# A change to a kernel

A Trainium2 kernel in raw Bass. Each change is traced through the code before it is run; then its result is given, and at the end why.

## The inputs

From the reference program:

~~~python
kernel_name = 'mk_decoder_postln_d1_seqx_r4_5c9d6a'
~~~

The reference program's inputs, by name, type and shape:

~~~text
x: float32 [16, 256, 256]
ctx_1024: float32 [16, 77, 256]
L0_attn_W_qkv: float32 [256, 768]
L0_attn_W_out: float32 [256, 256]
L0_xattn_Wq: float32 [256, 256]
L0_xattn_bq: float32 [256]
L0_xattn_Wk: float32 [256, 256]
L0_xattn_bk: float32 [256]
L0_xattn_Wv: float32 [256, 256]
L0_xattn_bv: float32 [256]
L0_xattn_Wo: float32 [256, 256]
L0_xattn_bo: float32 [256]
L0_ffn_router_w: float32 [256, 14]
L0_ffn_w1: float32 [14, 256, 512]
L0_ffn_b1: float32 [14, 512]
L0_ffn_w2: float32 [14, 512, 256]
L0_ffn_b2: float32 [14, 256]
~~~

## The kernel

This version passes the check below. Parts that the changes do not touch are left out, as marked.

~~~python
from contextlib import ExitStack
import concourse.bass as bass
import numpy as np
from concourse import mybir
P = 128
F32 = mybir.dt.float32
U32 = mybir.dt.uint32
I32 = mybir.dt.int32
ALU = mybir.AluOpType
ACT = mybir.ActivationFunctionType
AX = mybir.AxisListType.X
EPS = 1e-5
class Signal:
    def __init__(self, sem, per, unit=1):
        self.sem, self.per, self.unit = sem, per, unit
# ... lines 16 to 18 left out
def wait(eng, sig, b, k=None):
    if isinstance(b, int) and b < 0:
        return
    eng.wait_ge(sig.sem, sig.at(b, k))
def decoder_layer(nc, x, ctx_in, w_qkv, w_out, wq, bq, wk, bk, wv, bv, wo, bo, router_w, w1, b1, w2, b2, out):
    B, S, D = x.shape
    K2 = ctx_in.shape[1]
    E, _, F = w1.shape
    H = 16
    DH = D // H
# ... lines 29 to 31 left out
    KC = D // P
    FC = F // P
    HH = H // KC
    NT = B * S // P
    TPB = S // P
    NTILE = NT + E - 1
    LIST = B * S
    LIST_ROWS = E * LIST + (E - 1) * P
    RW = 64
    SCALE = float(DH) ** -0.5
# ... lines 42 to 48 left out
    with ExitStack() as top:
        def alloc(stack, name, shape, dt=F32):
            return stack.enter_context(nc.sbuf_tensor(name, shape, dt))
        def psum(name, shape):
            return top.enter_context(nc.psum_tensor(name, shape, F32))
        def signal(name, per, unit=1):
            return Signal(top.enter_context(nc.semaphore(name)), per, unit)
        ps_s = psum("ps_s", [P, 2, 512])
        ps_t = psum("ps_t", [P, 2, 512])
        ps_m = psum("ps_m", [P, 2, 512])
        ps_or = psum("ps_or", [P, 2, 512])
        ps_o, ps_r = ps_or[:, 0, :], ps_or[:, 1, :]
        w1s = alloc(top, "w1s", [P, E, KC, F])
        w2s = alloc(top, "w2s", [P, E, FC, D])
        logits = alloc(top, "logits", [P, TPB, E])
        lmax = alloc(top, "lmax", [P, TPB])
        ldif = alloc(top, "ldif", [P, TPB, E])
        lexp = alloc(top, "lexp", [P, TPB, E])
        lsum = alloc(top, "lsum", [P, TPB])
        ismax = alloc(top, "ismax", [P, TPB, E])
        best = alloc(top, "best", [P, TPB])
        onehot = alloc(top, "onehot", [P, RW])
        before = alloc(top, "before", [P, RW])
        rank = alloc(top, "rank", [P, TPB, E])
        place = alloc(top, "place", [P, TPB])
        place_i = alloc(top, "place_i", [P, TPB], U32)
        member = alloc(top, "member", [P, TPB, 2])
        batch_step = alloc(top, "batch_step", [P, TPB])
# ... lines 77 to 83 stand in the diff
        eps = alloc(top, "eps", [P, 1])
        neg_half = alloc(top, "neg_half", [P, 1])
        with ExitStack() as part1:
            def sb1(name, shape, dt=F32):
                return alloc(part1, name, shape, dt)
            wqkv_s = sb1("wqkv_s", [P, KC, 3 * D])
            wout_s = sb1("wout_s", [P, KC, D])
            wT = sb1("wT", [P, 4, KC, D])
            router_s = sb1("router_s", [P, KC, RW])
            bq_s = sb1("bq_s", [P, KC])
            bk_s = sb1("bk_s", [P, KC])
            bv_s = sb1("bv_s", [P, KC])
            bo_s = sb1("bo_s", [P, D])
            kmask = sb1("kmask", [P, HH])
            vmask = sb1("vmask", [P, CH, 64])
            xs = sb1("xs", [P, TPB, D])
            xres = sb1("xres", [P, TPB, D])
# ... lines 101 to 105 left out
            vA = sb1("vA", [P, NSEG, D])
# ... lines 107 to 113 left out
            oTa = sb1("oTa", [P, KC, S])
            oTx = sb1("oTx", [P, KC, S])
            sum1 = sb1("sum1", [P, D])
            sum2 = sb1("sum2", [P, D])
            sum1b = sb1("sum1b", [P, D])
            sum2b = sb1("sum2b", [P, D])
# ... lines 120 to 123 left out
            x1 = sb1("x1", [P, TPB, D])
            x1r = sb1("x1r", [P, TPB, D])
            x1T = sb1("x1T", [P, KC, S])
            qxT = sb1("qxT", [P, KC, S])
            ctx_s = sb1("ctx_s", [P, D])
# ... lines 129 to 132 left out
            x2s = sb1("x2s", [P, TPB, D])
            x2T = sb1("x2T", [P, KC, S])
        fill = x2T[:].rearrange("p c s -> p (c s)")
# ... lines 136 to 138 left out
        with ExitStack() as part2:
            def sb2(name, shape, dt=F32):
                return alloc(part2, name, shape, dt)
            t_i = sb2("t_i", [P, E], I32)
            n_e = sb2("n_e", [P, E])
# ... lines 144 to 157 stand in the diff
            xg = sb2("xg", [P, XR, D])
            xgT = sb2("xgT", [P, 2, D])
            hs = sb2("hs", [P, 2, F])
            hT = sb2("hT", [P, 2, FC, P])
            b2r = sb2("b2r", [P, XR, D])
            yb = sb2("yb", [P, 2, D])
            ys = sb2("ys", [P, 2, D])
            st3 = sb2("st3", [P, 2, 6])
            mv3 = sb2("mv3", [P, 2, 2])
            ve3 = sb2("ve3", [P, 2])
            rs3 = sb2("rs3", [P, 2])
# ... lines 169 to 175 stand in the diff
        wT_drained = signal("wT_drained", 1)
        bo_ready = signal("bo_ready", 1)
        carried = signal("carried", 1)
        x_loaded = signal("x_loaded", 1, 16)
        xres_loaded = signal("xres_loaded", 1, 16)
        ctx_loaded = signal("ctx_loaded", 1, 16)
        experts_loaded = signal("experts_loaded", 2, 16)
        x2_stored = [signal(f"x2_stored{t}", 1, 16) for t in range(TPB)]
# ... lines 184 to 201 left out
        kblk_made = signal("kblk_made", 1)
        kxblk_made = signal("kxblk_made", 1)
        x1r_made = signal("x1r_made", 1)
# ... lines 205 to 208 left out
        ln_done = {n: signal(f"ln_done{n}", 2) for n in (1, 2)}
        STAGES = ("max", "less_max", "is_max", "weigh", "first", "count", "onehot", "count_tile", "gate_sum", "gate",
                  "pick", "place")
        routed = signal("routed", len(STAGES))
        gate_exp_done = signal("gate_exp_done", 1)
# ... lines 214 to 220 stand in the diff
        dve2 = signal("dve2", 1)
# ... lines 222 to 228 stand in the diff
        gathered = [signal(f"gathered{m}", 1, 16) for m in range(XR)]
        b2_loaded = [signal(f"b2_loaded{m}", 1, 16) for m in range(XR)]
        slots_loaded = [signal(f"slots_loaded{m}", 1, 16) for m in range(XR)]
        stored = [signal(f"stored{m}", 1, 16) for m in range(XR)]
        def wait_ring(eng, ring, g, m, behind=0):
            wait(eng, ring[(m - behind) % XR], g + (m - behind) // XR)
        def exists(b):
            return not isinstance(b, int) or 0 <= b < B
# ... lines 237 to 253 left out
        LAST_LAG = 4
        FIRST_FULL = LAST_LAG + 1
# ... lines 256 to 265 left out
        def unit_before(n, i, by):
            for back in range(by, 24, by):
# ... lines 268 to 271 left out
        def wait_for(eng, signals, event):
            if event is not None:
                wait(eng, signals[event[0]], event[2], event[1])
        def bank_of(n):
            return ps_m[:, n % 2, 0:256]
# ... lines 277 to 284 left out
                    n, job, k, lag = jobs.pop(0)
                    if exists(i - lag):
                        yield what, (n, job, k, i - lag)
        block = top.enter_context(nc.Block())
        out_rows = out.rearrange("b s d -> (b s) d")
# ... lines 290 to 296 stand in the diff
                one(j, j // XR, j % XR)
            with eng.Fori(first // XR, last // XR) as g:
                for m in range(XR):
# ... lines 300 to 307 stand in the diff
            for i in range(B, B + LAST_LAG):
                iteration(eng, i)
        def settled(eng):
            eng.sem_inc(carried.sem, 1)
        def sp_iteration(sp, i):
            p, a, c, z = i, i - 1, i - 2, i - 3
            if exists(a):
                wait(sp, taken["oa"], a - 1, 1)
                sp.dma_start(xres[:], x_tiles(a)).then_inc(xres_loaded.sem, 16)
                wait(sp, computed["ctxT"], a - 1)
                sp.dma_start(ctx_s[0:K2, :], row_of(ctx_in, a)).then_inc(ctx_loaded.sem, 16)
            if exists(z):
                wait(sp, ln_done[2], z, 0)
                sp.dma_start(x2_tile(z, 0), x2s[:, 0, :]).then_inc(x2_stored[0].sem, 16)
                wait(sp, ln_done[2], z, 1)
                sp.dma_start(x2_tile(z, 1), x2s[:, 1, :]).then_inc(x2_stored[1].sem, 16)
            if not isinstance(i, int) or i < B - 1:
                wait(sp, computed["xT"], p)
                sp.dma_start(xs[:], x_tiles(p + 1)).then_inc(x_loaded.sem, 16)
        def row_of(t, b):
            if isinstance(b, int):
                return t[b]
            return t[bass.ds(b, 1)].rearrange("a s d -> (a s) d")
        def x_tiles(b):
            return row_of(x, b).rearrange("(t p) d -> p t d", p=P)
        def x2_tile(b, t):
            v = x2_dram.rearrange("(b t p) d -> b t p d", t=TPB, p=P)
            if isinstance(b, int):
                return v[b, t]
            return v[bass.ds(b, 1), t].rearrange("a p d -> (a p) d")
        def load_experts(sp, e):
            if isinstance(e, int):
                d1, d2, s1, s2 = w1s[:, e], w2s[:, e], w1[e], w2[e]
            else:
                d1 = w1s[:, bass.ds(e, 1)].rearrange("p a c f -> p (a c) f")
                d2 = w2s[:, bass.ds(e, 1)].rearrange("p a c f -> p (a c) f")
                s1 = w1[bass.ds(e, 1)].rearrange("a d f -> (a d) f")
                s2 = w2[bass.ds(e, 1)].rearrange("a d f -> (a d) f")
            sp.dma_start(d1, s1.rearrange("(c p) f -> p c f", p=P)).then_inc(experts_loaded.sem, 16)
            sp.dma_start(d2, s2.rearrange("(c p) d -> p c d", p=P)).then_inc(experts_loaded.sem, 16)
        @block.sync
        def _(sp):
# ... lines 350 to 371 stand in the diff
                if i < early:
                    load_experts(sp, i)
            with sp.Fori(FIRST_FULL, B - 1) as i:
                sp_iteration(sp, i)
# ... lines 376 to 382 stand in the diff
                row = sp.value_load(row_i[0:1, j:j + 1] if isinstance(j, int) else row_i[0:1, bass.ds(j, 1)],
                                    min_val=0, max_val=LIST_ROWS - P)
                dst = slots[:, j] if isinstance(j, int) else slots[:, bass.ds(j, 1)].rearrange("p a c -> p (a c)")
                wait_ring(sp, slots_loaded, g, m, XR)
                with nc.allow_non_contiguous_dma("a token's number and weight"):
                    sp.dma_start(dst, lists[bass.ds(row, P), :]).then_inc(slots_loaded[m].sem, 16)
            def one(j, g, m):
                if not isinstance(j, int) or j + 2 < NTILE:
                    slots_load(j + 2, g + (m + 2) // XR, (m + 2) % XR)
                e = sp.value_load(e_i[0:1, j:j + 1] if isinstance(j, int) else e_i[0:1, bass.ds(j, 1)],
                                  min_val=0, max_val=E - 1)
                wait(sp, f["bias_added"], j - XR)
                src = b2[bass.ds(e, 1), :].to_broadcast([P, D])
                sp.dma_start(b2r[:, m, :], src).then_inc(b2_loaded[m].sem, 16)
            slots_load(0, 0, 0)
            slots_load(1, 0, 1)
            for_tiles(sp, one, 0)
        def transpose(dst, src):
            return nc.tensor.transpose(dst, src, ident[:])
        def pe_scores(pe, n, i):
# ... lines 403 to 406 left out
            if kind == "a":
                wait(pe, taken["q"], b)
                wait(pe, kblk_made, b)
                for h in range(KC):
                    last = nc.tensor.matmul(ps_s[:, h, :], qT[:, h, k * SEG:(k + 1) * SEG],
                                            kblk[:, h, k].rearrange("p h k -> p (h k)"), start=True, stop=True)
            else:
                wait(pe, taken["qx"], b)
                wait(pe, kxblk_made, b)
                t, h = k // 2, k % 2
                for q in range(2):
                    last = nc.tensor.matmul(ps_s[:, q, 0:4 * K2], qxT[:, h, t * P:(t + 1) * P],
# ... lines 419 to 463 left out
        def pe_job(pe, n, job, k, b, i):
            dst = bank_of(n)
# ... lines 466 to 471 left out
            if job == "xT":
                wait(pe, x_loaded, b)
# ... lines 474 to 483 left out
            elif job == "ctxT":
                wait(pe, ctx_loaded, b)
# ... lines 486 to 499 left out
            elif job == "oa":
                wait(pe, norm_done["a"], b, k)
                last = project(lambda c: oTa[:, c, cols], lambda c: wout_s[:, c, :])
            elif job == "qx":
                wait(pe, taken["x1T"], b)
                last = project(lambda c: wT[:, 0, c, cols], lambda c: x1T[:, c, :])
            elif job == "kx":
                wait(pe, taken["ctxT"], b)
                for h in range(KC):
                    last = project(lambda c: wT[:, 1, c, h * P:(h + 1) * P],
                                   lambda c: ctxT3[:, c].rearrange("p r k -> p (r k)")[:, 0:P], dst[:, h * P:], P)
            elif job == "vx":
                wait(pe, taken["ctxT"], b)
                for m, ch in enumerate(range(2 * k, min(2 * k + 2, CH))):
                    off = ch * P % K2
                    last = project(
                        lambda c: ctxT3[:, c].rearrange("p r k -> p (r k)")[:, off:off + P],
                        lambda c: wT[:, 2, c].rearrange("p (h j) -> p h j", h=KC)[:, :, 32 * G0[ch]:32 * G0[ch] + 64],
                        dst[:, m * P:], P)
            elif job == "ox":
                wait(pe, norm_done["x"], b, 2 * k + 1)
                last = project(lambda c: oTx[:, c, cols], lambda c: wT[:, 3, c, :])
            elif job == "rt":
                wait(pe, taken["x2T"], b)
                for t in range(TPB):
                    last = project(lambda c: x2T[:, c, t * P:(t + 1) * P], lambda c: router_s[:, c, :],
                                   dst[:, t * RW:], RW)
            elif job == "rk":
                wait(pe, routed, b, STAGES.index("count_tile"))
                nc.tensor.matmul(dst[:, 0:RW], tri[:], onehot[:], start=True, stop=False)
                last = nc.tensor.matmul(dst[:, 0:RW], ones[:], before[:], start=False, stop=True)
            last.then_inc(computed[job].sem, 1)
        def pe_iteration(pe, i):
            for s in range(6):
                for what, job in step_of(PE_ORDER[s], s, i):
                    if what == "scores":
                        pe_scores(pe, s, i)
                    elif what == "probT":
                        pe_probT(pe, s - 1, i)
                    elif what == "attend":
                        pe_attend(pe, s - 2, i)
                    else:
# ... lines 542 to 567 stand in the diff
                wait(pe, f["xgT_copied"], j - 2)
                for c in range(KC):
                    last = transpose(ps_or[:, m % 2, c * P:(c + 1) * P], xg[:, m, c * P:(c + 1) * P])
                last.then_inc(f["xgT_done"].sem, 1)
            def expert_of(j):
                return pe.value_load(e_i[0:1, j:j + 1] if isinstance(j, int) else e_i[0:1, bass.ds(j, 1)],
# ... lines 574 to 579 stand in the diff
                        last = transpose(ps_t[:, (m - 1) % 2, c * P:(c + 1) * P],
# ... lines 581 to 603 stand in the diff
            for_tiles(pe, one, 1)
        def act_probT(act, n, i):
            kind, k, b, par = unit_at(n, i)
            if not exists(b):
                return
            wait(act, pT_done[kind], b, k)
            wait_for(act, pv_done, unit_before(n, i, 2))
            if kind == "a":
                last = nc.scalar.copy(probT[:, par, :], ps_t[:].rearrange("p b n -> p (b n)"))
            else:
                nc.scalar.copy(probT[:, par, 0:512], ps_t[:, 0, :])
                last = nc.scalar.copy(probT[0:LASTROWS, par, 512:640], ps_t[0:LASTROWS, 1, 0:P])
            last.then_inc(pT_copied[kind].sem, 1)
        def act_spread(act, n, i):
# ... lines 618 to 623 left out
            nc.scalar.copy(rden_s[:, par, 0:heads],
                           rden[:, par, 0:heads, None].to_broadcast([P, heads, DH])).then_inc(
                               spread_done[kind].sem, 1)
        def act_rden(act, n, i):
# ... lines 628 to 633 left out
            nc.scalar.copy(r_s[:, 0:width], ps_r[:, 0:width]).then_inc(r_copied[kind].sem, 1)
# ... lines 635 to 642 left out
        def act_take(act, n, job, k, b):
            src = bank_of(n)
# ... lines 645 to 647 left out
            if job == "xT":
# ... lines 649 to 652 left out
                dst = xkT[:, :, k].rearrange("p c w (r o k) -> p c w r o k", o=2, k=8)
# ... lines 654 to 660 left out
            elif job == "k":
                wait(act, kblk_made, b - 1)
                last = nc.scalar.copy(kT[:].rearrange("p c s k -> p (c s k)"), src)
            elif job == "v":
                wait(act, pv_done["a"], b - 1)
                dst = vA[:, k, :].rearrange("p (g o d) -> p g o d", o=2, d=DH)
# ... lines 667 to 673 left out
            elif job == "ctxT":
                wait(act, computed["kx"], b - 1)
                wait(act, computed["vx"], b - 1)
                for c in range(KC):
                    last = nc.scalar.copy(ctxT3[:, c], pair[:, c, None, 0:K2].to_broadcast([P, 3, K2]))
            elif job == "kx":
                wait(act, kxblk_made, b - 1)
                for c in range(KC):
                    last = nc.scalar.activation(kxT[:, c, :], pair[:, c, 0:K2], ACT.Identity, bias=bk_s[:, c:c + 1])
            elif job == "qx":
                wait(act, sc_done["x"], b - 1)
                last = nc.scalar.activation(qxT[:, k, :], src, ACT.Identity, bias=bq_s[:, k:k + 1])
            elif job == "x2T":
                wait(act, computed["rt"], b - 1)
                last = nc.scalar.copy(x2T[:, :, cols], pair)
            elif job == "rt":
                wait(act, routed, b - 1, STAGES.index("is_max"))
                last = nc.scalar.copy(logits[:], src[:, 0:TPB * RW].rearrange("p (t e) -> p t e", t=TPB)[:, :, 0:E])
            last.then_inc(taken[job].sem, 1)
        BY_DVE = ("oa", "ox", "vx", "rk")
        def act_gate_exp(act, b):
            if not exists(b):
                return
            wait(act, routed, b, STAGES.index("less_max"))
            wait(act, routed, b - 1, STAGES.index("gate_sum"))
            nc.scalar.activation(lexp[:].rearrange("p t e -> p (t e)"), ldif[:].rearrange("p t e -> p (t e)"),
                                 ACT.Exp).then_inc(gate_exp_done.sem, 1)
        def act_iteration(act, i):
            for s in range(6):
                for what, job in step_of(ACT_ORDER[s], s, i, lambda j: j not in BY_DVE):
# ... lines 704 to 709 left out
                    elif what == "exp":
                        act_exp(act, s, i)
                    elif what == "gate_exp":
                        act_gate_exp(act, i - 4)
                    else:
# ... lines 715 to 729 stand in the diff
                nc.scalar.copy(xgT[:, m % 2, :], ps_or[:, m % 2, 0:D]).then_inc(f["xgT_copied"].sem, 1)
            def one(j, g, m):
                if not isinstance(j, int) or 1 <= j <= NTILE:
                    e = act.value_load(e_i[0:1, j - 1:j] if isinstance(j, int) else e_i[0:1, bass.ds(j - 1, 1)],
                                       min_val=0, max_val=E - 1)
                    wait(act, f["hT_done"], j - 1)
                    wait(act, f["y_done"], j - 3)
                    for c in range(FC):
                        last = nc.scalar.activation(hT[:, (m - 1) % 2, c, :],
                                                    ps_t[:, (m - 1) % 2, c * P:(c + 1) * P], ACT.Gelu,
                                                    bias=b1t[:, bass.ds(e * FC + c, 1)])
                    last.then_inc(f["gelu_done"].sem, 1)
                if not isinstance(j, int) or j + 1 < NTILE:
# ... lines 743 to 745 left out
        def unit_views(kind, par):
            if kind == "a":
                return (ps_s[:].rearrange("p b (h k) -> p (b h) k", k=KEYS),
                        prob[:, par, :].rearrange("p (h k) -> p h k", k=KEYS), H, mx[:, par, :],
                        mx[:, par, :, None].to_broadcast([P, H, KEYS]))
            return (ps_s[:, :, 0:4 * K2].rearrange("p b (h k) -> p b h k", k=K2),
                    prob[:, par, 0:HH * K2].rearrange("p (b h k) -> p b h k", b=2, k=K2), HH,
                    mx[:, par, 0:HH].rearrange("p (b h) -> p b h", b=2),
                    mx[:, par, 0:HH].rearrange("p (b h) -> p b h", b=2)[:, :, :, None].to_broadcast([P, 2, 4, K2]))
# ... lines 755 to 764 left out
        def dve_denominator(dve, n, i):
# ... lines 766 to 770 left out
            nc.vector.tensor_reduce(den[:, par, 0:heads],
                                    prob[:, par, 0:heads * width].rearrange("p (h k) -> p h k", k=width),
                                    axis=AX, op=ALU.add).then_inc(sum_done[kind].sem, 1)
# ... lines 774 to 792 left out
        def dve_take(dve, n, job, k, b):
            src = bank_of(n)
            wait(dve, computed[job], b, k)
            if job == "vx":
# ... lines 797 to 799 left out
                nc.vector.tensor_tensor(vX[:, chunks], src[:, 0:m * P].rearrange("p (c h j) -> p c h j", c=m, h=KC),
                                        vmask[:, chunks, None, :].to_broadcast([P, m, KC, 64]),
                                        ALU.mult).then_inc(taken[job].sem, 1)
                return
            if job == "rk":
                nc.vector.tensor_copy(rank[:], src[:, 0:TPB * E].rearrange("p (t e) -> p t e", t=TPB)).then_inc(
# ... lines 806 to 810 left out
            if job == "oa":
                wait(dve, xres_loaded, b)
                add = xres[:, k, :]
            else:
                wait(dve, x1r_made, b)
                add = x1r[:, k, :]
            nc.vector.tensor_tensor(s[:], src, add, ALU.add).then_inc(taken[job].sem, 1)
# ... lines 818 to 825 left out
        def dve_layernorm(dve, which, k, b):
# ... lines 827 to 830 left out
            if which == 1:
                wait(dve, computed["x1T"], b - 1, 1)
                wait(dve, x1r_made, b - 1)
                dst = x1
            else:
                wait(dve, computed["x2T"], b - 1, k)
                wait(dve, x2_stored[k], b - 1)
                dst = x2s
            nc.vector.tensor_scalar(dst[:, k, :], sums(which, k)[:], mv[:, q, 0:1], rstd[:, q:q + 1],
                                    ALU.subtract, ALU.mult).then_inc(ln_done[which].sem, 1)
        def dve_route(dve, stage, b):
# ... lines 842 to 844 left out
            if n == 0:
                wait(dve, taken["rt"], b)
                wait(dve, routed, b - 1)
            else:
                wait(dve, routed, b, n - 1)
# ... lines 850 to 853 left out
            elif stage == "less_max":
                wait(dve, gate_exp_done, b - 1)
# ... lines 856 to 866 left out
            elif stage == "onehot":
                last = nc.vector.tensor_tensor(hot, rows, best[:, :, None].to_broadcast([P, TPB, E]), ALU.is_equal)
            elif stage == "count_tile":
                last = nc.vector.tensor_tensor(before[:, E:2 * E], before[:, 0:E], onehot[:, 0:E], ALU.add)
            elif stage == "gate_sum":
                wait(dve, gate_exp_done, b)
                last = nc.vector.tensor_reduce(lsum[:], lexp[:], axis=AX, op=ALU.add)
            elif stage == "gate":
                for t in range(TPB):
                    wait(dve, entered[t], b - 1)
                last = nc.vector.reciprocal(member[:, :, 1], lsum[:])
            elif stage == "pick":
                wait(dve, taken["rk"], b)
                last = nc.vector.tensor_tensor(rank[:], rank[:], hot, ALU.mult)
            elif stage == "place":
                wait(dve, place_taken, b - 1)
                last = nc.vector.tensor_reduce(place[:], rank[:], axis=AX, op=ALU.add)
            last.then_inc(routed.sem, 1)
        def dve_iteration(dve, i):
# ... lines 886 to 902 left out
        @block.vector
        def _(dve):
            nc.vector.memset(vA[:].rearrange("p s d -> p (s d)"), 0.0)
            nc.vector.memset(router_s[:, :, E:], 0.0)
            nc.vector.memset(onehot[:], 0.0)
# ... lines 908 to 918 stand in the diff
                ins.then_inc(dve2.sem, 1)
                dve.wait_ge(dve2.sem, chain[0])
            wait(dve, routed, B - 1)
            link(nc.vector.tensor_tensor(before[:, 0:E], before[:, E:2 * E], onehot[:, E:2 * E], ALU.add))
            tail_of_part1(dve)
            nc.vector.memset(zeros[:], 0.0)
            nc.vector.memset(xg[:].rearrange("p m d -> p (m d)"), 0.0)
            dve.wait_ge(total_done.sem, 1)
            link(nc.vector.tensor_tensor(n_e[:], ps_s[:, 0, 0:E], round_up[:], ALU.add))
            link(nc.vector.tensor_copy(t_i[:], n_e[:]))
# ... lines 929 to 946 stand in the diff
                    wait(dve, f["y_done"], j - 2)
                    wait_ring(dve, b2_loaded, g, m, 2)
                    nc.vector.tensor_tensor(yb[:, q, :], ps_m[:, q, 0:D], b2r[:, r, :], ALU.add).then_inc(
                        f["bias_added"].sem, 1)
                    wait(dve, f["bias_added"], j - 2)
                    gates = (slots[:, j - 2, 1:2] if isinstance(j, int)
                             else slots[:, bass.ds(j - 2, 1), 1:2].rearrange("p a c -> p (a c)"))
                    nc.vector.scalar_tensor_tensor(ys[:, q, :], yb[:, q, :], gates, xg[:, r, :], ALU.mult,
                                                   ALU.add).then_inc(f["res_done"].sem, 1)
# ... lines 956 to 960 left out
                if not isinstance(j, int) or j < NTILE:
                    wait(dve, f["h_done"], j)
                    wait(dve, f["hT_done"], j - 2)
                    nc.vector.tensor_copy(hs[:, m % 2, :], ps_s[:, m % 2, :]).then_inc(f["h_copied"].sem, 1)
                if not isinstance(j, int) or 2 <= j <= NTILE + 1:
# ... lines 966 to 968 left out
                    nc.vector.tensor_scalar(yo[:, r, :], ys[:, q, :], mv3[:, q, 0:1], rs3[:, q:q + 1],
                                            ALU.subtract, ALU.mult).then_inc(f["ln3_done"].sem, 1)
            for_tiles(dve, one, 3)
        def pool_rstd(pool, which, k, b):
# ... lines 973 to 977 left out
            nc.gpsimd.tensor_tensor(ve[:, q:q + 1], mv[:, q, 1:2], eps[:], ALU.add).then_inc(eps_added[which].sem, 1)
# ... lines 979 to 981 left out
        def pool_iteration(pool, i):
            p, a, c, z = i, i - 1, i - 2, i - 3
            pool_rstd(pool, 2, 0, z)
            if exists(c):
                wait(pool, taken["kx"], c)
                wait(pool, sc_done["x"], c - 1)
                for h in range(KC):
                    last = nc.gpsimd.tensor_tensor(kxblk[:, h], kxT[:, h, None, :].to_broadcast([P, HH, K2]),
                                                   kmask[:, :, None].to_broadcast([P, HH, K2]), ALU.mult)
                last.then_inc(kxblk_made.sem, 1)
            pool_rstd(pool, 2, 1, z)
            if exists(c):
                wait(pool, ln_done[1], c)
                wait(pool, taken["ox"], c - 1)
                nc.gpsimd.tensor_tensor(x1r[:], x1[:], bo_s[:, None, :].to_broadcast([P, TPB, D]),
                                        ALU.add).then_inc(x1r_made.sem, 1)
            pool_rstd(pool, 1, 0, a)
            pool_rstd(pool, 1, 1, a)
            if exists(p):
                wait(pool, taken["k"], p)
                wait(pool, sc_done["a"], p - 1)
                for h in range(KC):
                    last = nc.gpsimd.tensor_tensor(
                        kblk[:, h], kT[:, h, :, None, :].to_broadcast([P, NSEG, HH, KEYS]),
                        kmask[:, None, :, None].to_broadcast([P, NSEG, HH, KEYS]), ALU.mult)
                last.then_inc(kblk_made.sem, 1)
            pool_enter(pool, i - 4)
        def pool_enter(pool, b):
            if not exists(b):
                return
            wait(pool, routed, b)
            for t in range(TPB):
                wait(pool, entered[t], b - 1)
            settled(pool)
            nc.gpsimd.tensor_copy(place_i[:], place[:]).then_inc(place_taken.sem, 1)
            nc.gpsimd.tensor_tensor(member[:, :, 0], member[:, :, 0], batch_step[:], ALU.add).then_inc(
                token_stepped.sem, 1)
            for t in range(TPB):
                wait(pool, place_taken, b)
                wait(pool, token_stepped, b)
                settled(pool)
                nc.gpsimd.indirect_dma_start(lists, bass.IndirectOffsetOnAxis(ap=place_i[:, t:t + 1], axis=0),
                                             member[:, t, :], None, bounds_check=LIST_ROWS - 1,
                                             oob_is_err=False).then_inc(entered[t].sem, 16)
        @block.gpsimd
        def _(pool):
            made = [0]
            def link(ins):
                made[0] += 1
# ... lines 1031 to 1045 stand in the diff
                                 pattern=[[DH, HH]], channel_multiplier=-1))
            for c in range(CH):
                v = vmask[:, c, :].rearrange("p (h d) -> p h d", d=DH)
                off = c * P - 2 * G0[c] * K2
                link(g.affine_select(out=v, in_=v, compare_op=ALU.is_ge, fill=0.0, base=off,
                                     pattern=[[-K2, 4], [0, DH]], channel_multiplier=1))
                link(g.affine_select(out=v, in_=v, compare_op=ALU.is_ge, fill=0.0, base=K2 - 1 - off,
                                     pattern=[[K2, 4], [0, DH]], channel_multiplier=-1))
            link(g.memset(tri[:], 1.0))
            link(g.affine_select(out=tri[:], in_=tri[:], compare_op=ALU.is_gt, fill=0.0, base=0, pattern=[[1, P]],
                                 channel_multiplier=-1))
# ... lines 1057 to 1063 stand in the diff
                        allow_small_or_imprecise_dtypes=True))
            link(g.iota(round_up[:], pattern=[[-LIST, E]], base=P - 1, channel_multiplier=0,
# ... lines 1066 to 1076 stand in the diff
                return slots[:, j, 0:1] if isinstance(j, int) else slots[:, bass.ds(j, 1), 0:1].rearrange("p a c -> p (a c)")
            def gather(j, g, m):
                wait(pool, f["res_done"], j - XR)
                wait(pool, f["xgT_done"], j - XR)
                wait_ring(pool, gathered, g, m, XR)
                wait_ring(pool, slots_loaded, g, m)
# ... lines 1083 to 1086 left out
                nc.gpsimd.indirect_dma_start(xg[:, m, :], None, x2_dram,
                                             bass.IndirectOffsetOnAxis(ap=idx_g[:, m:m + 1], axis=0),
                                             bounds_check=B * S - 1, oob_is_err=False).then_inc(gathered[m].sem, 16)
            def one(j, g, m):
                if not isinstance(j, int) or j >= 3:
# ... lines 1092 to 1097 left out
                    nc.gpsimd.indirect_dma_start(out_rows, bass.IndirectOffsetOnAxis(ap=idx_s[:, r:r + 1], axis=0),
                                                 yo[:, r, :], None, bounds_check=B * S - 1,
                                                 oob_is_err=False).then_inc(stored[r].sem, 16)
                if not isinstance(j, int) or 2 <= j <= NTILE + 1:
# ... lines 1102 to 1104 left out
                    nc.gpsimd.tensor_tensor(ve3[:, q:q + 1], mv3[:, q, 1:2], eps[:], ALU.add).then_inc(f["ve3_done"].sem, 1)
# ... lines 1106 to 1108 left out
                if not isinstance(j, int) or j + 2 < NTILE:
# ... lines 1110 to 1113 left out
            for j in range(NTILE - XR, NTILE):
# ... lines 1115 to 1132 left out
~~~

## The check

Each version is built for the chip and then run in the instruction-level simulator with its race detector on. The run must end, and the outputs must be finite and agree with the reference within bounds. A version can fail by a data race, a semaphore race, a deadlock, NaN or inf, wrong values, a read of memory that it has not written, or a refusal by the build. The simulator fills memory that was never written with NaN and refuses most reads of bytes that still belong to an earlier tile.

## Change 1, to the kernel above

~~~diff
--- before.py
+++ after.py
@@ -77,7 +77,7 @@
         rev = alloc(top, "rev", [P, E])
         tri = alloc(top, "tri", [P, P])
         round_up = alloc(top, "round_up", [P, E])
-        tile_no = alloc(top, "tile_no", [P, NTILE])
+        tile_no = alloc(top, "tile_no", [P, 1])
         ident = alloc(top, "ident", [P, P])
         ones = alloc(top, "ones", [P, P])
         b1t = alloc(top, "b1t", [P, E * FC])
@@ -144,14 +144,13 @@
             t_e = sb2("t_e", [P, E])
             tb_e = sb2("tb_e", [P, E])
             zeros = sb2("zeros", [P, E])
-            ended = sb2("ended", [P, NTILE, E])
-            ended_t = sb2("ended_t", [P, NTILE, E])
-            e_f = sb2("e_f", [P, NTILE])
-            e_c = sb2("e_c", [P, NTILE])
-            e_i = sb2("e_i", [P, NTILE], I32)
-            start_f = sb2("start_f", [P, NTILE])
-            row_f = sb2("row_f", [P, NTILE])
-            row_i = sb2("row_i", [P, NTILE], I32)
+            ended = sb2("ended", [P, E])
+            ended_t = sb2("ended_t", [P, E])
+            e_f = sb2("e_f", [P, 1])
+            start_f = sb2("start_f", [P, 1])
+            plan_f = sb2("plan_f", [P, 2])
+            plan_i = sb2("plan_i", [P, 2, NTILE], I32)
+            row_i, e_i = plan_i[:, 0, :], plan_i[:, 1, :]
             slots = sb2("slots", [P, NTILE, 2])
             idx_g = sb2("idx_g", [P, XR], U32)
             idx_s = sb2("idx_s", [P, XR], U32)
@@ -169,7 +168,13 @@
             yo = sb2("yo", [P, XR, D])
         lists = nc.dram_tensor("token_lists", (LIST_ROWS, 2), F32, kind="Internal").ap()
         x2_dram = nc.dram_tensor("x2_rows", (B * S, D), F32, kind="Internal").ap()
+        square_loaded = signal("square_loaded", 4, 16)
+        qkv_loaded = signal("qkv_loaded", 1, 16)
         w_loaded = signal("w_loaded", 1, 16)
+        ident_made = signal("ident_made", 1)
+        squares_done = signal("squares_done", 1)
+        b1_done = signal("b1_done", 1)
+        b1_copied = signal("b1_copied", 1)
         consts_made = signal("consts_made", 1)
         consts_ready = signal("consts_ready", 1)
         wT_ready = signal("wT_ready", 1)
@@ -214,7 +219,7 @@
         place_taken = signal("place_taken", 1)
         token_stepped = signal("token_stepped", 1)
         entered = [signal(f"entered{t}", 1, 16) for t in range(TPB)]
-        part1_signals = [*entered, routed, gate_exp_done, place_taken, token_stepped, x_loaded, xres_loaded, ctx_loaded, *x2_stored, kblk_made, kxblk_made, x1r_made]
+        part1_signals = [routed, gate_exp_done, place_taken, token_stepped, x_loaded, xres_loaded, ctx_loaded, *x2_stored, kblk_made, kxblk_made, x1r_made]
         for group in (spread_done, sc_done, pT_done, r_done, pv_done, max_done, sub_done, exp_done, sum_done, rec_done, pT_copied,
                       r_copied, norm_done, computed, taken, stats_done, mean_done, eps_added, rstd_done, ln_done):
             part1_signals += group.values()
@@ -222,7 +227,9 @@
         fill_made = signal("fill_made", 1)
         lists_filled = signal("lists_filled", 2, 16)
         total_done = signal("total_done", 1)
-        plan_ready = signal("plan_ready", 2)
+        plan_made = signal("plan_made", 2)
+        plan_spread = signal("plan_spread", 1)
+        plan_ready = signal("plan_ready", 1)
         f_names = ("idx_g_made", "idx_s_made", "xgT_done", "xgT_copied", "h_done", "h_copied", "hT_done", "gelu_done", "y_done",
                    "bias_added", "res_done", "st3_done", "mv3_done", "ve3_done", "rs3_done", "ln3_done")
         f = {n: signal(n, 1) for n in f_names}
@@ -290,7 +297,7 @@
         def tail_of_part1(eng):
             for sig in part1_signals:
                 wait(eng, sig, B - 1)
-        N_LOADS = 12
+        N_LOADS = 7
         def for_tiles(eng, one, extra):
             first, last = 2 * XR, (NTILE - 2) // XR * XR
             for j in range(first):
@@ -300,8 +307,10 @@
                     one(g * XR + m, g, m)
             for j in range(last, NTILE + extra):
                 one(j, j // XR, j % XR)
-        def loop_batches(eng, iteration):
-            for i in range(FIRST_FULL):
+        def loop_batches(eng, iteration, after_first):
+            iteration(eng, 0)
+            after_first()
+            for i in range(1, FIRST_FULL):
                 iteration(eng, i)
             with eng.Fori(FIRST_FULL, B) as i:
                 iteration(eng, i)
@@ -350,22 +359,22 @@
             def load(dst, src):
                 sp.dma_start(dst, src).then_inc(w_loaded.sem, 16)
             sp.dma_start(xs[:], x_tiles(0)).then_inc(x_loaded.sem, 16)
-            load(wqkv_s[:], w_qkv.rearrange("(c p) n -> p c n", p=P))
             for n, w in enumerate((wq, wk, wv, wo)):
                 raw = w_raw[n // 2][:, n % 2, 0:KC * D].rearrange("p (c d) -> p c d", c=KC)
-                load(raw, w.rearrange("(c p) d -> p c d", p=P))
+                sp.dma_start(raw, w.rearrange("(c p) d -> p c d", p=P)).then_inc(square_loaded.sem, 16)
+            sp.dma_start(wqkv_s[:], w_qkv.rearrange("(c p) n -> p c n", p=P)).then_inc(qkv_loaded.sem, 16)
             load(wout_s[:], w_out.rearrange("(c p) n -> p c n", p=P))
             load(router_s[:, :, 0:E], router_w.rearrange("(c p) n -> p c n", p=P))
+            for dst, src in ((bq_s, bq), (bk_s, bk), (bv_s, bv)):
+                with nc.allow_non_contiguous_dma("a bias of 256 values, by partition"):
+                    load(dst[:], src.rearrange("(c p) -> p c", p=P))
+            load(bo_s[:], bo.rearrange("(a d) -> a d", a=1).to_broadcast([P, D]))
+            load(oTa[0:E * FC, 0, 0:P], b1.rearrange("e (c p) -> (e c) p", p=P))
             sp.wait_ge(fill_made.sem, 1)
             flat_lists = lists.rearrange("(p r) c -> p (r c)", p=P)
             half = LIST_ROWS // P // 2 * 2
             sp.dma_start(flat_lists[:, 0:half], fill[:, 0:half]).then_inc(lists_filled.sem, 16)
             sp.dma_start(flat_lists[:, half:], fill[:, 0:2 * (LIST_ROWS // P) - half]).then_inc(lists_filled.sem, 16)
-            for dst, src in ((bq_s, bq), (bk_s, bk), (bv_s, bv)):
-                with nc.allow_non_contiguous_dma("a bias of 256 values, by partition"):
-                    load(dst[:], src.rearrange("(c p) -> p c", p=P))
-            load(bo_s[:], bo.rearrange("(a d) -> a d", a=1).to_broadcast([P, D]))
-            load(oTa[0:E * FC, 0, 0:P], b1.rearrange("e (c p) -> (e c) p", p=P))
             early = E - (B - 1 - FIRST_FULL)
             for i in range(FIRST_FULL):
                 sp_iteration(sp, i)
@@ -376,7 +385,7 @@
                 load_experts(sp, i - (FIRST_FULL - early))
             for i in range(B - 1, B + LAST_LAG):
                 sp_iteration(sp, i)
-            sp.wait_ge(plan_ready.sem, 2)
+            sp.wait_ge(plan_ready.sem, 1)
             for sig in entered:
                 wait(sp, sig, B - 1)
             def slots_load(j, g, m):
@@ -542,26 +551,37 @@
                         pe_job(pe, *job, i)
         @block.tensor
         def _(pe):
-            pe.wait_ge(w_loaded.sem, 16 * N_LOADS)
-            pe.wait_ge(consts_ready.sem, 1)
+            pe.wait_ge(ident_made.sem, 1)
+            wait(pe, square_loaded, 0)
             for n in range(4):
                 raw = w_raw[n // 2][:, n % 2, 0:KC * D].rearrange("p (c d) -> p c d", c=KC)
                 ps = (ps_s, ps_t)[n // 2][:, n % 2, :]
                 for c in range(KC):
                     for r in range(KC):
                         last = transpose(ps[:, c * D + r * P:c * D + (r + 1) * P], raw[:, r, c * P:(c + 1) * P])
-            nc.tensor.transpose(ps_o[:, 0:E * FC], oTa[0:E * FC, 0, 0:P],
-                                ident[0:E * FC, 0:E * FC]).then_inc(wT_ready.sem, 1)
-            pe.wait_ge(wT_drained.sem, 1)
-            for c in range(KC):
-                last = nc.tensor.matmul(ps_m[:, 0, 0:D], bv_s[:, c:c + 1].to_broadcast([P, P]), wT[:, 3, c, :],
-                                        start=(c == 0), stop=(c == KC - 1))
-            last.then_inc(wT_ready.sem, 1)
-            pe.wait_ge(bo_ready.sem, 1)
-            loop_batches(pe, pe_iteration)
+            last.then_inc(squares_done.sem, 1)
+            wait(pe, qkv_loaded, 0)
+            def biases():
+                pe.wait_ge(w_loaded.sem, 16 * N_LOADS)
+                nc.tensor.transpose(ps_o[:, 0:E * FC], oTa[0:E * FC, 0, 0:P],
+                                    ident[0:E * FC, 0:E * FC]).then_inc(b1_done.sem, 1)
+                pe.wait_ge(wT_drained.sem, 1)
+                for c in range(KC):
+                    last = nc.tensor.matmul(ps_r[:, 0:D], bv_s[:, c:c + 1].to_broadcast([P, P]), wT[:, 3, c, :],
+                                            start=(c == 0), stop=(c == KC - 1))
+                last.then_inc(wT_ready.sem, 1)
+                pe.wait_ge(consts_ready.sem, 1)
+                pe.wait_ge(b1_copied.sem, 1)
+                pe.wait_ge(bo_ready.sem, 1)
+            loop_batches(pe, pe_iteration, biases)
             pe.wait_ge(dve2.sem, 2)
             nc.tensor.matmul(ps_s[:, 0, 0:RW], ones[:], before[:], start=True, stop=True).then_inc(total_done.sem, 1)
-            pe.wait_ge(plan_ready.sem, 2)
+            pe.wait_ge(plan_made.sem, 2)
+            for c in range(2):
+                last = nc.tensor.matmul(ps_s[:, 1, c * RW:(c + 1) * RW], plan_f[:, c:c + 1].to_broadcast([P, P]),
+                                        ident[:, 0:RW], start=True, stop=True)
+            last.then_inc(plan_spread.sem, 1)
+            pe.wait_ge(plan_ready.sem, 1)
             pe.wait_ge(experts_loaded.sem, 32 * E)
             def gathered_rows(j, g, m):
                 wait_ring(pe, gathered, g, m)
@@ -574,6 +594,10 @@
                                      min_val=0, max_val=E - 1)
             def one(j, g, m):
                 if not isinstance(j, int) or 1 <= j <= NTILE:
+                    e_before = expert_of(j - 1)
+                if not isinstance(j, int) or j < NTILE:
+                    e_now = expert_of(j)
+                if not isinstance(j, int) or 1 <= j <= NTILE:
                     wait(pe, f["h_copied"], j - 1)
                     wait(pe, f["gelu_done"], j - 3)
                     for c in range(FC):
@@ -581,23 +605,21 @@
                                          hs[:, (m - 1) % 2, c * P:(c + 1) * P])
                     last.then_inc(f["hT_done"].sem, 1)
                 if not isinstance(j, int) or j < NTILE:
-                    e = expert_of(j)
                     wait(pe, f["xgT_copied"], j)
                     wait(pe, f["h_copied"], j - 2)
                     for c in range(KC):
                         last = nc.tensor.matmul(ps_s[:, m % 2, :], xgT[:, m % 2, c * P:(c + 1) * P],
-                                                w1s[:, bass.ds(e, 1), c, :].rearrange("p a f -> p (a f)"),
+                                                w1s[:, bass.ds(e_now, 1), c, :].rearrange("p a f -> p (a f)"),
                                                 start=(c == 0), stop=(c == KC - 1))
                     last.then_inc(f["h_done"].sem, 1)
                 if not isinstance(j, int) or j + 1 < NTILE:
                     gathered_rows(j + 1, g + (m + 1) // XR, (m + 1) % XR)
                 if not isinstance(j, int) or 1 <= j <= NTILE:
-                    e = expert_of(j - 1)
                     wait(pe, f["gelu_done"], j - 1)
                     wait(pe, f["bias_added"], j - 3)
                     for c in range(FC):
                         last = nc.tensor.matmul(ps_m[:, (m - 1) % 2, 0:D], hT[:, (m - 1) % 2, c, :],
-                                                w2s[:, bass.ds(e, 1), c, :].rearrange("p a f -> p (a f)"),
+                                                w2s[:, bass.ds(e_before, 1), c, :].rearrange("p a f -> p (a f)"),
                                                 start=(c == 0), stop=(c == FC - 1))
                     last.then_inc(f["y_done"].sem, 1)
             gathered_rows(0, 0, 0)
@@ -715,15 +737,19 @@
                         act_take(act, *job)
         @block.scalar
         def _(act):
-            act.wait_ge(wT_ready.sem, 1)
+            act.wait_ge(squares_done.sem, 1)
             for n in range(4):
                 ps = (ps_s, ps_t)[n // 2][:, n % 2, :]
-                nc.scalar.copy(wT[:, n].rearrange("p c d -> p (c d)"), ps)
-            nc.scalar.copy(b1t[:], ps_o[:, 0:E * FC]).then_inc(wT_drained.sem, 1)
-            act.wait_ge(consts_ready.sem, 1)
-            wait(act, lists_filled, 0)
-            loop_batches(act, act_iteration)
-            act.wait_ge(plan_ready.sem, 2)
+                last = nc.scalar.copy(wT[:, n].rearrange("p c d -> p (c d)"), ps)
+            last.then_inc(wT_drained.sem, 1)
+            act.wait_ge(dve2.sem, 1)
+            def biases():
+                act.wait_ge(b1_done.sem, 1)
+                nc.scalar.copy(b1t[:], ps_o[:, 0:E * FC]).then_inc(b1_copied.sem, 1)
+                act.wait_ge(consts_ready.sem, 1)
+                wait(act, lists_filled, 0)
+            loop_batches(act, act_iteration, biases)
+            act.wait_ge(plan_ready.sem, 1)
             def rows_copy(j, m):
                 wait(act, f["xgT_done"], j)
                 wait(act, f["h_done"], j - 2)
@@ -908,11 +934,12 @@
             nc.vector.memset(batch_step[:], float(S))
             nc.vector.memset(eps[:], EPS)
             nc.vector.memset(neg_half[:], -0.5).then_inc(dve2.sem, 1)
-            dve.wait_ge(wT_ready.sem, 2)
-            dve.wait_ge(w_loaded.sem, 16 * N_LOADS)
-            nc.vector.tensor_tensor(bo_s[:], ps_m[:, 0, 0:D], bo_s[:], ALU.add).then_inc(bo_ready.sem, 1)
-            dve.wait_ge(consts_ready.sem, 1)
-            loop_batches(dve, dve_iteration)
+            def biases():
+                dve.wait_ge(wT_ready.sem, 1)
+                dve.wait_ge(w_loaded.sem, 16 * N_LOADS)
+                nc.vector.tensor_tensor(bo_s[:], ps_r[:, 0:D], bo_s[:], ALU.add).then_inc(bo_ready.sem, 1)
+                dve.wait_ge(consts_ready.sem, 1)
+            loop_batches(dve, dve_iteration, biases)
             chain = [1]
             def link(ins):
                 chain[0] += 1
@@ -929,18 +956,18 @@
             link(nc.vector.tensor_scalar(t_i[:], t_i[:], 7, None, ALU.logical_shift_right))
             link(nc.vector.tensor_copy(t_e[:], t_i[:]))
             link(nc.vector.tensor_tensor_scan(tb_e[:], zeros[:], t_e[:], 0.0, ALU.add, ALU.add))
-            link(nc.vector.tensor_tensor(ended[:], tb_e[:, None, :].to_broadcast([P, NTILE, E]),
-                                         tile_no[:, :, None].to_broadcast([P, NTILE, E]), ALU.is_le))
+            link(nc.vector.tensor_scalar(ended[:], tb_e[:], tile_no[:], None, ALU.is_le))
+            link(nc.vector.scalar_tensor_tensor(ended_t[:], tb_e[:], tile_no[:], t_e[:], ALU.is_le, ALU.mult))
             link(nc.vector.tensor_reduce(e_f[:], ended[:], axis=AX, op=ALU.add))
-            link(nc.vector.tensor_tensor(ended_t[:], ended[:], t_e[:, None, :].to_broadcast([P, NTILE, E]), ALU.mult))
             link(nc.vector.tensor_reduce(start_f[:], ended_t[:], axis=AX, op=ALU.add))
             link(nc.vector.tensor_tensor(start_f[:], tile_no[:], start_f[:], ALU.subtract))
-            link(nc.vector.scalar_tensor_tensor(row_f[:], e_f[:], float(LIST // P), start_f[:], ALU.mult, ALU.add))
-            link(nc.vector.tensor_scalar(row_f[:], row_f[:], float(P), None, ALU.mult))
-            nc.vector.tensor_copy(row_i[:], row_f[:]).then_inc(plan_ready.sem, 1)
-            link(nc.vector.tensor_scalar(e_c[:], e_f[:], float(E - 1), None, ALU.min))
-            nc.vector.tensor_copy(e_i[:], e_c[:]).then_inc(plan_ready.sem, 1)
-            dve.wait_ge(plan_ready.sem, 2)
+            link(nc.vector.scalar_tensor_tensor(start_f[:], e_f[:], float(LIST // P), start_f[:], ALU.mult, ALU.add))
+            nc.vector.tensor_scalar(plan_f[:, 1:2], e_f[:], float(E - 1), None, ALU.min).then_inc(plan_made.sem, 1)
+            nc.vector.tensor_scalar(plan_f[:, 0:1], start_f[:], float(P), None, ALU.mult).then_inc(plan_made.sem, 1)
+            dve.wait_ge(plan_spread.sem, 1)
+            nc.vector.tensor_copy(plan_i[:], ps_s[:, 1, 0:2 * RW].rearrange("p (c j) -> p c j", c=2)[:, :, 0:NTILE]).then_inc(
+                plan_ready.sem, 1)
+            dve.wait_ge(plan_ready.sem, 1)
             def one(j, g, m):
                 if not isinstance(j, int) or 2 <= j <= NTILE + 1:
                     q, r = (m - 2) % 2, (m - 2) % XR
@@ -1031,15 +1058,16 @@
                 ins.then_inc(consts_made.sem, 1)
                 pool.wait_ge(consts_made.sem, made[0])
             g = nc.gpsimd
+            link(g.memset(ident[:], 0.0))
+            link(g.affine_select(out=ident[:], in_=ident[:], compare_op=ALU.not_equal, fill=1.0, base=0,
+                                 pattern=[[-1, P]], channel_multiplier=1))
+            pool.sem_inc(ident_made.sem, 1)
             pairs = fill.rearrange("p (r c) -> p r c", c=2)
             link(g.memset(pairs[:, :, 0], float(B * S)))
             g.memset(pairs[:, :, 1], 0.0).then_inc(fill_made.sem, 1)
-            link(g.memset(ident[:], 0.0))
             link(g.memset(ones[:], 1.0))
             link(g.memset(kmask[:], 1.0))
             link(g.memset(vmask[:].rearrange("p c j -> p (c j)"), 1.0))
-            link(g.affine_select(out=ident[:], in_=ident[:], compare_op=ALU.not_equal, fill=1.0, base=0,
-                                 pattern=[[-1, P]], channel_multiplier=1))
             link(g.affine_select(out=kmask[:], in_=kmask[:], compare_op=ALU.is_ge, fill=0.0, base=0,
                                  pattern=[[-DH, HH]], channel_multiplier=1))
             link(g.affine_select(out=kmask[:], in_=kmask[:], compare_op=ALU.is_ge, fill=0.0, base=DH - 1,
@@ -1057,7 +1085,7 @@
             link(g.iota(rev[:], pattern=[[-1, E]], base=E, channel_multiplier=0, allow_small_or_imprecise_dtypes=True))
             link(g.iota(member[:, :, 0], pattern=[[P, TPB]], base=-S, channel_multiplier=1,
                         allow_small_or_imprecise_dtypes=True))
-            link(g.iota(tile_no[:], pattern=[[1, NTILE]], base=0, channel_multiplier=0,
+            link(g.iota(tile_no[:], pattern=[[0, 1]], base=0, channel_multiplier=1,
                         allow_small_or_imprecise_dtypes=True))
             link(g.memset(before[:], 0.0))
             link(g.iota(before[0:1, E:2 * E], pattern=[[LIST, E]], base=0, channel_multiplier=0,
@@ -1066,11 +1094,12 @@
                         allow_small_or_imprecise_dtypes=True))
             pool.wait_ge(dve2.sem, 1)
             g.memset(ve[:], 0.0).then_inc(consts_ready.sem, 1)
-            pool.wait_ge(bo_ready.sem, 1)
-            wait(pool, lists_filled, 0)
-            loop_batches(pool, pool_iteration)
+            def biases():
+                pool.wait_ge(bo_ready.sem, 1)
+                wait(pool, lists_filled, 0)
+            loop_batches(pool, pool_iteration, biases)
             tail_of_part1(pool)
-            pool.wait_ge(plan_ready.sem, 2)
+            pool.wait_ge(plan_ready.sem, 1)
             for t in range(TPB):
                 pool.wait_ge(x2_stored[t].sem, 16 * B)
             def token(j):
~~~

### Trace

1. The diff in order.
- `tile_no` shrinks to [P,1]. `ended`, `ended_t`, `e_f` and `start_f` lose the tile axis. `plan_f` [P,2] and `plan_i` [P,2,NTILE] are new, with `row_i` and `e_i` as views of `plan_i`.
- New semaphores: `square_loaded` (4×16), `qkv_loaded`, `ident_made`, `squares_done`, `b1_done`, `b1_copied`, `plan_made`, `plan_spread`. `plan_ready` drops to 1.
- `entered` leaves `part1_signals`, and `N_LOADS` goes from 12 to 7.
- `loop_batches` runs iteration 0, then `after_first()`, then the rest.
- SP: loads are reordered and the bias loads go before `fill_made`.
- PE: squares go first, then iteration 0, then `biases`. The bv product moves from ps_m to `ps_r`. Two spread matmuls go into ps_s bank 1, and expert loads are hoisted.
- ACT, DVE and Pool: waits move into `biases`.
- DVE: the plan is computed per partition. Pool: `ident` comes first, and `tile_no` counts partitions.

2. Load counts. Loads on `w_loaded` are wout, router, bq, bk, bv, bo and b1, so 7, and `16 * N_LOADS` = 112. The four squares and qkv account for the other 5 of 12. PE's `wait(pe, square_loaded, 0)` should mean 4×16 = 64. `at` is not printed, but `routed` with per = 12 is used the same way, without k, for "all". 64 is the full total of that semaphore, so no partial completion of four concurrent DMAs can meet it.

3. Is `ident` complete when `ident_made` rises? A standalone increment is not a completion signal in general. Here both ident instructions go through `link`, which ends in `pool.wait_ge(consts_made.sem, made[0])`. The memset gives 1 and the affine_select gives 2; the wait for 2 passes before `pool.sem_inc`. That orders all eight cores' writes before PE's transposes. The later `fill_made` memset follows a linked memset of column 0, so both columns are complete for SP.

4. Weight staging. PE transposes `w_raw` into ps_s and ps_t, and `squares_done` rides on the last transpose. ACT waits for it and drains four banks; `wT_drained` rides on the last copy. The definition of `w_raw` is left out, so could a buffer it aliases be overwritten in iteration 0? ACT's iteration 0 comes after `squares_done`. Pool's `kblk` write waits for `taken["k"]`, which ACT raises later. DVE takes attention data only after PE scores, issued behind the transposes; matmuls complete in program order. Each possible printed writer is behind the transposes.

5. Iteration 0 on PE before the bias waits. Jobs of batch 0 need xs (`x_loaded`), wqkv (`qkv_loaded`) and ident. They write ps_m through `bank_of`. The old bv product held ps_m bank 0; it is now in ps_r, so ps_m is free. ACT's `v` take writes vA after `act.wait_ge(dve2.sem, 1)`, which sits on the last DVE memset and therefore behind the vA memset in DVE's in-order queue. Pool's kblk uses `kmask`, made and waited for by Pool itself.

6. Does iteration 0 use oTa, ps_o, ps_r, wout or bq? b1 is staged in `oTa[0:E * FC, 0, 0:P]` until `biases`, so a norm write in iteration 0 would destroy it. `unit_at` is left out. The printed neighbours give the lag: SP loads `xres` for a = i-1 at iteration i, Pool does `pool_rstd(pool, 1, ..., a)` with a = i-1 and `kxblk` with c = i-2, and `kblk` for p is Pool's last work of an iteration before `pool_enter`. Attention output of batch 0 thus belongs to iteration 1. ctx is also first loaded for a = 0 at i = 1, so cross projections with bq and bk come later. In iteration 1 PE has passed `b1_copied` and `bo_ready`.

7. Inside `biases`. PE writes ps_o (bank 0 of ps_or), increments `b1_done`, then after `wT_drained` writes ps_r (bank 1). ACT reads bank 0 while PE writes bank 1: different banks, no collision. DVE reads ps_r after `wT_ready` 1, and PE does not touch it again before `bo_ready`. ACT gets bq_s and bk_s through `b1_done`, since PE waited for 112 first. Pool gets bo_s through `bo_ready`, and DVE gets vmask through `consts_ready`. ACT still waits for `lists_filled` before x2T, whose first write is at iteration 3 or later; Pool waits before its first `pool_enter` at i = 4.

8. Can these waits form a cycle? PE iteration 0 needs ACT takes; ACT needs `squares_done` and `dve2` 1, both already issued. Pool's `consts_ready` needs `dve2` 1 only, and its iteration 0 needs `taken["k"]`. DVE has no batch with b ≥ 0 to reduce in iteration 0, then waits for `wT_ready`, which PE raises after its own iteration 0 and `wT_drained`. SP's `fill_made` comes from early Pool work, and all seven w loads precede that wait. No cycle.

9. Dropping `entered` from the tail. The scatter reads `member` and `place_i`, both allocated in `top`, so part 2 does not overlay them. It writes `lists`, whose reader is SP's `slots_load`, behind `for sig in entered: wait(sp, sig, B - 1)`. DVE's last rewrite of member is behind its `entered[t], b - 1` wait. The order is kept.

10. Plan arithmetic. `tile_no` = p. On partition p, `ended[e]` = tb_e[e] ≤ p, and `ended_t` = (tb_e ≤ p)·t_e in (scalar, then tensor) order. e_f counts ended experts and start_f = p − sum. Then start_f = e_f·LIST/P + start_f; column 0 is start_f·P and column 1 is min(e_f, E−1). These match the former formulas with j = p. Every producer is linked before its reader. The in-place start_f forms are one element per partition. `plan_made` reaches 2 only when both columns are complete.

11. Spread matmul. out[m,j] = Σ_k plan_f[k,c]·ident[k,j] = plan_f[j,c] on every m. All 128 rows of plan_f are finite, because the `ones` product puts counts on each partition; rows past NTILE meet zeros. Values are moderate integers times 1.0. A second `start=True` in the same bank clears bits, not data (the Trainium skill's PSUM page), and neither column range accumulates later, so c=0's columns 0..63 survive.

12. Is NTILE ≤ 64? `early = E - (B - 1 - FIRST_FULL)` must lie in 0..5 for the load indices to be valid, so B ≤ E+6. NTILE = 2B+E−1 ≤ 3E+11, with S = 256. w1s and w2s cost about 8 KiB·E per partition, so E=16 already takes 128 KiB, and even that gives at most 59. A larger E is excluded by the printed input shapes, which give E = 14.

13. Reading it back. DVE waits for `plan_spread`, then copies [P,2,NTILE] fp32 PSUM to int32 SBUF: one PSUM input, legal. `plan_ready` 1 gates SP, PE, ACT, Pool and DVE; no printed wait for 2 remains. PE next writes ps_s bank 1 at tile 1, after `plan_ready`. ps_s bank 0 was read into n_e long before.

14. Hoisted experts. At j=0 only `e_now` is set and used. At j=NTILE only `e_before`=e(NTILE−1). A middle trip sets both, e(j−1) for w2s and e(j) for w1s. The number of value loads per tile is unchanged, and two values stay live. `plan_i` views index like ps_o and ps_r. The data is smaller than the removed [P,NTILE,E] tiles, and eight more semaphores against roughly 130 stay under the 256 on the core, of which some are reserved.

15. Weighing. No fault was found on the printed lines. The riskiest new access is PE's late read of b1 staged in oTa, closed by the i−1 lag of self attention seen in SP and Pool. Second is the 64-column spread, closed by the bound on NTILE. Unseen `unit_at`, `w_raw` and job tables leave some doubt. The version is expected to pass.

Verdict before the run: it passes the check (chance of passing: 84 in 100).

### Result

The version passed the check.

## Why change 1 passed

A near version failed with a data race:

~~~text
RaceCondition: Single-core race (core 0)
WRITE(vA) without proper synchronization with prior op WRITE(vA) which is DVE instruction #1, but this WRITE is only synchronized with DVE instructions through #0.
Prior Instruction I-5435 : DVE Memset out=[dt.float32@vA_set:[[512, 128], [1, 512]]] mode=Const constant=0 
Current Instruction I-3824 : ACT TensorCopy wait:S[computed_v]>=1 out=[dt.float32@vA_set:[[512, 64], [32, 8], [1, 16]]] in=[dt.float32@ps_m_set:[[1024, 64], [32, 8], [1, 16]]] 
~~~

From that version to this one:

~~~diff
--- before.py
+++ after.py
@@ -743,4 +743,5 @@
                 last = nc.scalar.copy(wT[:, n].rearrange("p c d -> p (c d)"), ps)
             last.then_inc(wT_drained.sem, 1)
+            act.wait_ge(dve2.sem, 1)
             def biases():
                 act.wait_ge(b1_done.sem, 1)
~~~

The fragile place is ACT's first write to `vA`. DVE zeroes the buffer with `nc.vector.memset(vA[:]...)`, and ACT's `v` take later copies into parts of it. Before the change ACT ran `act.wait_ge(consts_ready.sem, 1)` ahead of its first iteration. Pool raises `consts_ready` only after `pool.wait_ge(dve2.sem, 1)`, so that wait also covered the memset.

The change moves the `consts_ready` wait into `biases`, which `loop_batches` calls after iteration 0. The waits left on the printed path to the first `v` take (`squares_done`, `computed["v"]`, and behind them `ident_made`, `square_loaded`, `qkv_loaded`, `x_loaded`) come from PE, Pool or DMA; none follows the DVE memset.

The near version lacks `act.wait_ge(dve2.sem, 1)`. Its message names exactly this pair: I-5435, `DVE Memset` on `vA`, and I-3824, `ACT TensorCopy wait:S[computed_v]>=1`, two writes with no order. The passing version adds the wait. `dve2` first rises on the `neg_half` memset, issued after the `vA` memset on VectorE's strict FIFO queue, and the checker accepts that as covering it. The rule that two writes to the same bytes need an order comes from the message; the lost path comes from the code.

The trace in hindsight. The forecast was right. Step 5 decided it: it names `act.wait_ge(dve2.sem, 1)` and ties it to the `vA` memset, which is the pair in the near version's message. Step 15 then ranks the `oTa` staging and the 64-column spread as riskiest and leaves this line out. 

Steps 4, 6 and 8 rest partly on left-out lines or inference: the `w_raw` definition, `unit_at` and the job tables, and DVE's work in iteration 0. Step 14's "roughly 130" semaphores is an estimate. The pass settles, for the simulator, that no race or deadlock arises from those orders and that the plan values are right for the tested inputs. It settles nothing about the chip.

To carry over. When a startup wait is moved behind the first loop iteration, list every memset or constant it covered through another engine, and check that each first writer or reader in that iteration still has a wait reaching it, as ACT's `vA` copy has through `dve2`.
